# A change to a kernel

A Trainium2 kernel in Tile. Each change is traced through the code before it is run; then its result is given, and at the end why.

## The inputs

From the reference program:

~~~python
kernel_name = 'mk_metaformer_d2_conv_nchw128_67af74'
~~~

The reference program's inputs, by name, type and shape:

~~~text
x: float32 [4, 128, 128, 128]
L0_conv_w_off: float32 [18, 128, 3, 3]
L0_conv_w_conv: float32 [128, 128, 3, 3]
L0_ffn_router_w: float32 [128, 8]
L0_ffn_router_b: float32 [8]
L0_ffn_expert_w: float32 [8, 128, 128]
L0_ffn_expert_b: float32 [8, 128]
L1_conv_alphas: float32 [128, 128]
L1_conv_betas: float32 [128, 128]
L1_ffn_gate_w: float32 [64, 128]
L1_ffn_gate_b: float32 [64]
L1_ffn_weight1: float32 [64, 129, 512]
L1_ffn_weight2: float32 [64, 513, 128]
~~~

## The kernel

This version passes the check below. Parts that the changes do not touch are left out, as marked.

~~~python
from contextlib import ExitStack
import concourse.bass as bass
import concourse.tile as tile
from concourse import mybir
from concourse.masks import make_identity
from concourse._compat import with_exitstack
F32 = mybir.dt.float32
I32 = mybir.dt.int32
U32 = mybir.dt.uint32
AF = mybir.ActivationFunctionType
ALU = mybir.AluOpType
AX = mybir.AxisListType
PSUM = bass.MemoryType.PSUM
DRAM = bass.MemoryType.DRAM
P = 128
NB = 4
# ... lines 17 to 22 stand in the diff
TAPS = 9
EPS_C = 1e-6
EPS_T = 1e-5
RB = 8
# ... lines 27 to 36 stand in the diff
    def __init__(self, tc, engine):
        self.tc, self.engine = tc, engine
    def __getattr__(self, name):
        issue = getattr(self.engine, name)
        def issued(*args, **kwargs):
            return self.tc.keep_in_program_order(issue(*args, **kwargs))
        return issued
class Engines:
    def __init__(self, tc):
        nc = tc.nc
        self.tensor, self.vector = InOrder(tc, nc.tensor), InOrder(tc, nc.vector)
        self.scalar, self.gpsimd = InOrder(tc, nc.scalar), InOrder(tc, nc.gpsimd)
        self.sync = InOrder(tc, nc.sync)
class Turns:
    def __init__(self):
        self.slot = 0
        self.hop = 1
        self.jobs = []
        self.filled = {}
    def start(self, job, wait=0):
        self.jobs.append([job, self.slot + wait, False])
# ... lines 58 to 65 left out
    def steps(self):
        for one in self.jobs[:]:
            while one[1] <= self.slot and not one[2]:
# ... lines 69 to 81 left out
def row_groups():
    groups = []
# ... lines 84 to 88 left out
def runs_of(runs, first, step):
    if len({n for _, _, n in runs}) > 1:
        return [(slice(s, s + n), first(y, n)) for s, y, n in runs]
    (_, y, n), (_, z, _) = runs
    ap = first(y, n)
    dims = list(ap.ap)
    return [
        (
            slice(0, 2 * n),
            bass.AP(ap.tensor, ap.offset, [dims[0], [(z - y) * step, 2]] + dims[1:]),
        )
    ]
@with_exitstack
def metaformer_kernel(
    ctx: ExitStack,
    tc: tile.TileContext,
    x: bass.AP,
    w_off: bass.AP,
    w_conv: bass.AP,
    router_w: bass.AP,
    router_b: bass.AP,
    expert_w: bass.AP,
    expert_b: bass.AP,
    alphas: bass.AP,
    gate_w: bass.AP,
    gate_b: bass.AP,
    weight1: bass.AP,
    weight2: bass.AP,
    out: bass.AP,
):
    nc = tc.nc
    out_cm = out.rearrange("b c h w -> b c (h w)")
    const = ctx.enter_context(tc.tile_pool(name="const", bufs=1))
    dram = ctx.enter_context(tc.tile_pool(name="dram", bufs=1, space=DRAM))
    ident = const.tile([P, P], F32, name="ident")
    make_identity(nc, ident)
    eps_c = const.tile([P, 1], F32, name="eps_c")
# ... lines 126 to 135 stand in the diff
        nc.vector.reciprocal(r, r)
        return r
    def layernorm(pool, src, dst, n, eps, tag):
        st = pool.tile([P, n, 6], F32, name=f"{tag}_st", tag=f"{tag}_st")
        mv = pool.tile([P, n, 2], F32, name=f"{tag}_mv", tag=f"{tag}_mv")
        for i in range(n):
            nc.vector.bn_stats(st[:, i, :], src(i))
            nc.vector.bn_aggr(mv[:, i, :], st[:, i, :])
        r = rstd_of(pool, mv, n, eps, tag)
        nb = pool.tile([P, n], F32, name=f"{tag}_nb", tag=f"{tag}_nb")
        nc.vector.scalar_tensor_tensor(nb, mv[:, :, 0], -1.0, r, ALU.mult, ALU.mult)
        for i in range(n):
            nc.scalar.activation(
                dst(i), src(i), AF.Identity, bias=nb[:, i : i + 1], scale=r[:, i : i + 1]
            )
    with ExitStack() as main:
        wts = main.enter_context(tc.tile_pool(name="wts", bufs=1))
        pa = main.enter_context(tc.tile_pool(name="pa", bufs=2))
        pt = main.enter_context(tc.tile_pool(name="pt", bufs=1))
        pw = main.enter_context(tc.tile_pool(name="pw", bufs=2))
        pg = main.enter_context(tc.tile_pool(name="pg", bufs=AHEAD))
        pb = main.enter_context(tc.tile_pool(name="pb", bufs=2))
        p_x = main.enter_context(tc.tile_pool(name="p_x", bufs=BANKS, space=PSUM))
        p_s = main.enter_context(tc.tile_pool(name="p_s", bufs=1, space=PSUM))
        tabs = main.enter_context(tc.tile_pool(name="tabs", bufs=2, space=DRAM))
        def bank(shape, name):
            return p_x.tile(shape, F32, name=name, tag="bank")
        eng = Engines(tc)
# ... lines 164 to 166 left out
        class Image:
            def __init__(self, b):
                self.b = b
                self.table = tabs.tile([TW * TC, 2 * P], F32, name=f"table{b}", tag="table")
                self.grid = self.table.rearrange("(i j) e -> i j e", j=TC)
                self.index = pw.tile([P, P, TAPS], I32, name=f"index{b}", tag="index")
                self.weight = {}
                self.xc = {}
                self.z = {}
                self.tails = {}
                self.read = self.normed = self.continued = self.sent = 0
                self.offsets = self.placed = 0
                self.left = 0
            def load(self, t):
                self.xc[t] = pa.tile([P, RB, P], F32, name="xc", tag="xc")
                eng.sync.dma_start(
                    out=self.xc[t], in_=x[self.b, :, t * RB : (t + 1) * RB, :]
# ... lines 184 to 196 left out
        woff_sb = wts.tile([P, 3, 6 * TAPS], F32, name="woff_sb")
        nc.sync.dma_start(out=woff_sb, in_=w_off)
        wconv_sb = wts.tile([P, TAPS, P], F32, name="wconv_sb")
        nc.sync.dma_start(out=wconv_sb, in_=w_conv)
        rw_sb = wts.tile([P, E0], F32, name="rw_sb")
        nc.sync.dma_start(out=rw_sb, in_=router_w)
        rb_bc = wts.tile([P, E0], F32, name="rb_bc")
        nc.sync.dma_start(out=rb_bc, in_=router_b.unsqueeze(0).to_broadcast([P, E0]))
        ew_sb = wts.tile([P, E0, P], F32, name="ew_sb")
        nc.sync.dma_start(out=ew_sb, in_=expert_w.rearrange("e d c -> d e c"))
        eb_sb = wts.tile([4 * E0, 4, P], F32, name="eb_sb")
        nc.vector.memset(eb_sb, 0.0)
        for s in range(4):
            nc.sync.dma_start(out=eb_sb[s * E0 : (s + 1) * E0, s, :], in_=expert_b)
        zeros = wts.tile([P, 4 * P], F32, name="zeros")
        nc.vector.memset(zeros, 0.0)
        pads = [wts.tile([P, 4, P + 2], F32, name=f"pad{i}") for i in range(3)]
        for pad in pads:
# ... lines 215 to 224 stand in the diff
            nc.gpsimd.affine_select(
                out=flip,
                in_=flip,
                compare_op=ALU.not_equal,
                fill=1.0,
                base=base,
                pattern=[[1, P]],
                channel_multiplier=1,
            )
        by_i = wts.tile([P, CB, 3, 3], I32, name="by_i")
        nc.gpsimd.iota(by_i, pattern=[[1, CB], [1, 3], [0, 3]], base=0, channel_multiplier=0)
        by = wts.tile([P, CB, TAPS], F32, name="by")
        nc.vector.tensor_copy(by, by_i.rearrange("p y a b -> p y (a b)"))
        bx_i = wts.tile([P, 3, 3], I32, name="bx_i")
        nc.gpsimd.iota(bx_i, pattern=[[0, 3], [1, 3]], base=0, channel_multiplier=1)
        bx = wts.tile([P, TAPS], F32, name="bx")
        nc.vector.tensor_copy(bx, bx_i.rearrange("p a b -> p (a b)"))
        e_i = wts.tile([P, E0], I32, name="e_i")
        nc.gpsimd.iota(e_i, pattern=[[1, E0]], base=0, channel_multiplier=0)
        e_f = wts.tile([P, E0], F32, name="e_f")
# ... lines 245 to 251 left out
        def scales(pool, mv, n, eps, tag):
            r = pool.tile([P, n], F32, name=f"{tag}_rs", tag=f"{tag}_rs")
            eng.scalar.activation(r, mv[:, :, 1], AF.Sqrt, bias=eps)
            yield 1
            eng.vector.reciprocal(r, r)
# ... lines 257 to 265 left out
        def transposes(src, n, by=None):
            tr = bank([P, n, P], "tr")
# ... lines 268 to 281 left out
        def block(im, t):
# ... lines 283 to 298 left out
            def half(h):
                j = 2 * t + h
                yield FILL
                tr = transposes(lambda i: xc[:, 4 * h + i, :], 4)
# ... lines 303 to 318 left out
                tr = transposes(lambda i: ent[:, 1 + 4 * h + i, :], 4)
# ... lines 320 to 325 left out
                po = bank([6 * TAPS, 4, P], "po")
# ... lines 327 to 343 left out
                tr = bank([P, 4, 6 * TAPS], "tr")
# ... lines 345 to 378 left out
            pairs = ent[:, 0:2, :].rearrange("p i c -> p (i c)").unsqueeze(1)
            pairs = bass.AP(
# ... lines 381 to 387 left out
        def axis_of(pos, which):
            lo = pt.tile([P, CB, TAPS], F32, name=f"lo{which}", tag=f"lo{which}")
# ... lines 390 to 404 left out
        def positions(im, q):
            rows = slice(q * CB, (q + 1) * CB)
            z = im.z.pop(q).rearrange("p y (a o) -> p y a o", a=3)
            off = pt.tile([P, CB, 2 * TAPS], F32, name="off", tag="off")
            eng.vector.tensor_tensor(off, z[:, 0:CB, 0, :], z[:, 1 : CB + 1, 1, :], ALU.add)
            eng.vector.tensor_tensor(off, off, z[:, 2 : CB + 2, 2, :], ALU.add)
# ... lines 411 to 413 left out
            py = pt.tile([P, CB, TAPS], F32, name="py", tag="py")
            eng.vector.scalar_tensor_tensor(
                py, by, float(q * CB), off[:, :, :, 0], ALU.add, ALU.add
            )
            px = pt.tile([P, CB, TAPS], F32, name="px", tag="px")
            eng.vector.tensor_tensor(
                px, off[:, :, :, 1], bx.unsqueeze(1).to_broadcast([P, CB, TAPS]), ALU.add
# ... lines 421 to 423 left out
            xlo, wx = yield from axis_of(px, "x")
            eng.vector.scalar_tensor_tensor(xlo, ylo, float(TC), xlo, ALU.mult, ALU.add)
            eng.vector.tensor_copy(im.index[:, rows, :], xlo)
            im.weight[q] = pw.tile(
                [P, CB, TAPS, 4], F32, name=f"weight{im.b}_{q}", tag="weight", bufs=3 * P // CB // 2
            )
            for s in range(4):
                if s % 2 == 0:
                    yield 1
                eng.vector.tensor_tensor(
                    im.weight[q][:, :, :, s], wy[:, s % 2], wx[:, s // 2], ALU.mult
                )
            im.left -= 1
        def table_of(im, pitch):
            base = turns.slot
            im.left = P // RB + 1 + P // CB
            for t in range(P // RB + 1):
                while turns.slot < base + int(t * pitch):
# ... lines 442 to 449 stand in the diff
                for s, rows in runs_of(
                    self.runs,
                    lambda y, n: x[self.b, :, y : y + n, :].rearrange("c y x -> c (y x)"),
                    P,
                ):
                    eng.sync.dma_start(
                        out=self.xg[:, s, :].rearrange("p s x -> p (s x)"), in_=rows
                    )
            def weights(self, parity):
                self.w = spread[:, parity]
                for s, y, n in self.runs:
                    while n:
                        c = min(n, CB - y % CB)
                        w = self.im.weight[y // CB][:, y % CB : y % CB + c]
                        eng.scalar.copy(
                            self.w[:, s : s + c], w.rearrange("p y k s -> p y (k s)")
                        )
                        s, y, n = s + c, y + c, n - c
            def convolved(self, k0, sT):
                yield 1
                if k0 == 0:
                    eng.tensor.matmul(sums, lhsT=ident, rhs=self.xg, start=True, stop=False)
                for i in range(3):
                    eng.tensor.matmul(
                        sums,
                        lhsT=wconv_sb[:, k0 + i, :],
                        rhs=sT[:, i],
                        start=False,
                        stop=(k0 + i + 1 == TAPS),
                    )
                    if i < 2:
                        yield 1
                if k0 + 3 == TAPS:
                    yield turns.hop
                    yield from mixed(self)
        class Row:
            def __init__(self, group, s):
                self.group, self.s = group, s
                self.y = group.rows[s]
        class Chunk:
            def __init__(self, row, k0):
                self.row, self.k0 = row, k0
                self.shared = k0 > 0
            def gather(self):
                self.g = pg.tile([P, 3, 4, P], F32, name="g", tag="g")
                for i in range(3):
                    k = self.k0 + i
                    eng.gpsimd.indirect_dma_start(
                        out=self.g[:, i].rearrange("p s c -> p (s c)"),
                        out_offset=None,
                        in_=self.row.group.im.table,
                        in_offset=bass.IndirectOffsetOnAxis(
                            ap=self.row.group.im.index[:, self.row.y, k : k + 1], axis=0
                        ),
                    )
            def weighted(self):
                n = 2 if self.shared else 3
                gf = self.g[:, 0:n].rearrange("p k s c -> p (k s) c")
                w = self.row.group.w[:, self.row.s, 4 * self.k0 : 4 * (self.k0 + n)]
                eng.vector.tensor_tensor(
                    gf, gf, w.unsqueeze(2).to_broadcast(list(gf.shape)), ALU.mult
                )
            def weighted_too(self):
                g, y = self.g[:, 2], self.row.y
                w = self.row.group.im.weight[y // CB]
                for v in range(4):
                    eng.scalar.activation(
                        g[:, v, :], g[:, v, :], AF.Copy, scale=w[:, y % CB, self.k0 + 2, v : v + 1]
                    )
            def summed(self):
                self.tr = bank([P, 3, P], "trg")
                for i in range(3):
                    for v in range(4):
                        eng.tensor.matmul(
                            self.tr[:, i, :],
                            lhsT=self.g[:, i, v, :],
                            rhs=ident,
# ... lines 527 to 529 left out
                        )
            def moved(self):
                group, s = self.row.group, self.row.s
                if s == 0:
                    group.sT = pb.tile([P, 3, 4, P], F32, name="sT", tag="sT")
# ... lines 535 to 540 stand in the diff
            eng.scalar.copy(x1T, sums)
            yield 1
# ... lines 543 to 549 stand in the diff
            for s in range(4):
                if s == 2:
                    yield 1
                stats(pb, x1[:, s, :], mv[:, s, :], "b")
            yield FILL
            pl = bank([P, 4, E0], "pl")
# ... lines 556 to 558 left out
            rs = pb.tile([P, 4], F32, name="b_rs", tag="b_rs")
            eng.scalar.activation(rs, mv[:, :, 1], AF.Sqrt, bias=eps_t)
            yield turns.hop - 1
            eng.vector.reciprocal(rs, rs)
            rs_e = rs.unsqueeze(2).to_broadcast([P, 4, E0])
            lg = pb.tile([P, 4, E0], F32, name="lg", tag="lg")
            eng.vector.tensor_tensor(lg, pl, rs_e, ALU.mult)
            eng.vector.tensor_tensor(lg, lg, rb_bc.unsqueeze(1).to_broadcast([P, 4, E0]), ALU.add)
            yield 1
            m8 = pb.tile([P, 4, E0], F32, name="m8", tag="m8")
            i8 = pb.tile([P, 4, E0], U32, name="i8", tag="i8")
            for s in range(4):
                eng.vector.max(out=m8[:, s, :], in_=lg[:, s, :])
            share = pb.tile([P, 4, 2], F32, name="share", tag="share")
            e2 = pb.tile([P, 4], F32, name="e2", tag="e2")
# ... lines 574 to 579 stand in the diff
            eng.vector.tensor_copy(ix, i8[:, :, 0:2])
            yield 1
            eng.vector.tensor_scalar(share[:, :, 0], e2, 1.0, None, ALU.add)
            eng.vector.reciprocal(share[:, :, 0], share[:, :, 0])
            eng.vector.tensor_tensor(share[:, :, 1], e2, share[:, :, 0], ALU.mult)
            oh = pb.tile([P, 4, 2, E0], F32, name="oh", tag="oh")
            eng.vector.tensor_tensor(
                oh.rearrange("p s j e -> p (s j) e"),
                e_f.unsqueeze(1).to_broadcast([P, 8, E0]),
                ix.rearrange("p s j -> p (s j)").unsqueeze(2).to_broadcast([P, 8, E0]),
                ALU.is_equal,
            )
            yield 1
            eng.vector.tensor_tensor(
                oh.rearrange("p s j e -> p (s j) e"),
                oh.rearrange("p s j e -> p (s j) e"),
                share.rearrange("p s j -> p (s j)").unsqueeze(2).to_broadcast([P, 8, E0]),
                ALU.mult,
            )
            gate = pb.tile([P, 4, E0], F32, name="gate", tag="gate")
            eng.vector.tensor_tensor(gate, oh[:, :, 0, :], oh[:, :, 1, :], ALU.add)
            scaled = pb.tile([P, 4, E0], F32, name="scaled", tag="scaled")
            eng.vector.tensor_tensor(scaled, gate, rs_e, ALU.mult)
            yield 1
            yield FILL
            pg_t = bank([4 * E0, P], "pg_t")
            eng.tensor.transpose(pg_t, gate.rearrange("p s e -> p (s e)"), ident)
            yield turns.hop
            gT = pb.tile([4 * E0, P], F32, name="gT", tag="gT")
            eng.scalar.copy(gT, pg_t)
# ... lines 610 to 627 left out
            for n in range(9):
# ... lines 629 to 631 left out
                pe = filled.pop(0)[1]
                if n == 0:
                    eng.vector.tensor_tensor(x1, x1, pe, ALU.add)
                    continue
                s, h = (n - 1) // 2, (n - 1) % 2
                for e in range(4):
                    eng.vector.scalar_tensor_tensor(
                        x1[:, s, :],
                        pe[:, e, :],
                        scaled[:, s, 4 * h + e : 4 * h + e + 1],
                        x1[:, s, :],
                        ALU.mult,
                        ALU.add,
                    )
                if h == 1:
                    stats(pb, x1[:, s, :], mv[:, s, :], "c")
            yield 1
            rn = yield from scales(pb, mv, 4, eps_c, "c")
            yield 1
            xn1 = pb.tile([P, 4, P], F32, name="xn1", tag="xn1", bufs=1)
            normalise(lambda i: x1[:, i, :], lambda i: xn1[:, i, :], 4, rn)
            yield 1
            yield FILL
            tr = transposes(lambda i: xn1[:, i, :], 4, by=flip)
            yield turns.hop
            xfT = pb.tile([P, 4, P], F32, name="xfT", tag="xfT", bufs=1)
            eng.scalar.copy(xfT, tr)
            yield 1
            yield FILL
            ps = bank([P, 4, P], "ps")
            for s in range(4):
                eng.tensor.matmul(
# ... lines 664 to 670 stand in the diff
                if s % 2 == 0:
                    yield 1
                stats(pb, x2[:, s, :], mv[:, s, :], "d")
            yield 1
            rn = yield from scales(pb, mv, 4, eps_t, "d")
            for s, rows in runs_of(runs, lambda y, n: x2_cols(b)[:, y * P : (y + n) * P], P):
                eng.sync.dma_start(out=rows, in_=x2[:, s, :].rearrange("p s c -> p (s c)"))
            yield 1
            tn2 = pb.tile([P, 4, P], F32, name="tn2", tag="tn2", bufs=1)
            normalise(lambda i: x2[:, i, :], lambda i: tn2[:, i, :], 4, rn)
            yield 1
            yield FILL
            tr = transposes(lambda i: tn2[:, i, :], 4)
            yield turns.hop
            tn2T = pb.tile([P, 4, P], F32, name="tn2T", tag="tn2T", bufs=1)
# ... lines 686 to 702 stand in the diff
        images = {0: first}
        first.border()
        turns.start(table_of(first, pitch=5))
        while turns.jobs:
            turns.steps()
            turns.fills(0)
# ... lines 709 to 718 stand in the diff
                        for row in four:
                            chunk = Chunk(row, k0)
                            chunk.gather()
                            yield chunk
        source = in_turn()
        chunk = [next(source) for _ in range(AHEAD)]
        turns.hop = 2
        start = turns.slot + 2
        chunk[0].row.group.weights(0)
        n = -1
        while n < total + 3 or turns.jobs:
            turns.slot = start + n
            b, k = divmod(n, slots)
            if k == 0 and b + 1 < NB:
                images[b + 1] = Image(b + 1)
                images[b + 1].border()
                pitch = (slots - AHEAD - BLOCK) / (P // RB)
                turns.start(table_of(images[b + 1], pitch))
            if n + 1 < total:
                chunk[n + 1].weighted()
            if 0 <= n - 2 < total:
                chunk[n - 2].moved()
            turns.steps()
            if n >= 0 and n + 3 < total and (n + 3) % 12 == 0:
                chunk[n + 3].row.group.weights((n + 3) // 12 % 2)
            if n + 1 < total and chunk[n + 1].shared:
                chunk[n + 1].weighted_too()
            if 0 <= n < total:
                chunk[n].summed()
                turns.fill()
            turns.fills(0)
            if 0 <= n - 2 < total:
                chunk[n - 2] = None
# ... lines 752 to 946 stand in the diff
    from concourse.bass_utils import run_bass_kernel_spmd
    w_off = inputs["L0_conv_w_off"].transpose(1, 3, 2, 0).reshape(P, 3, 6 * TAPS)
    w_conv = inputs["L0_conv_w_conv"].transpose(1, 2, 3, 0).reshape(P, TAPS, P)
    given = {
        "x": inputs["x"],
# ... lines 952 to 958 left out
        "gate_w": inputs["L1_ffn_gate_w"].T,
        "gate_b": inputs["L1_ffn_gate_b"],
        "weight1": inputs["L1_ffn_weight1"],
        "weight2": inputs["L1_ffn_weight2"],
# ... lines 963 to 965 left out
    for name, a in given.items():
        a = np.ascontiguousarray(a)
        arrays[f"in_{name}"] = a
        args.append(
            nc.dram_tensor(
                f"in_{name}", a.shape, mybir.dt.from_np(a.dtype), kind="ExternalInput"
            ).ap()
        )
    args.append(nc.dram_tensor("out_0", (NB, P, P, P), F32, kind="ExternalOutput").ap())
# ... lines 975 to 978 left out
~~~

## The check

Each version is built for the chip and then run in the instruction-level simulator with its race detector on. The run must end, and the outputs must be finite and agree with the reference within bounds. A version can fail by a data race, a semaphore race, a deadlock, NaN or inf, wrong values, a read of memory that it has not written, or a refusal by the build. The simulator fills memory that was never written with NaN and refuses most reads of bytes that still belong to an earlier tile. Tile gives a tile its slot at its first write; tiles of one tag take their slots in the order in which the code first writes them, while other ready work may be reordered; a deadlock over slots is found when the kernel is built.

## Change 1, to the kernel above

~~~diff
--- before.py
+++ after.py
@@ -17,6 +17,7 @@
 NTOK = P * P
 E0 = 8
 E1 = 64
+RUNS = 64
 HID = 512
 NJ = HID // P
 TOPK = 8
@@ -27,10 +28,9 @@
 CB = 16
 TW = P + 1
 TC = P + 2
-AHEAD = 9
+AHEAD = 8
 BANKS = 6
 BLOCK = 64
-LOWEST = -3.0e38
 FILL = "fill"
 DONE = "done"
 class InOrder:
@@ -126,10 +126,14 @@
     nc.vector.memset(eps_c, EPS_C)
     eps_t = const.tile([P, 1], F32, name="eps_t")
     nc.vector.memset(eps_t, EPS_T)
-    x2_d = dram.tile([NB * NTOK, P], F32, name="x2_d")
-    log_d = [dram.tile([2 * E1, NTOK], F32, name=f"log_d{p}") for p in range(NB // 2)]
+    x2_d = [dram.tile([2 * NTOK, P], F32, name=f"x2_d{p}") for p in range(NB // 2)]
     def x2_cols(b):
-        return x2_d[b * NTOK : (b + 1) * NTOK, :].rearrange("(x y) c -> x (y c)", y=P)
+        half = x2_d[b // 2][b % 2 * NTOK : (b % 2 + 1) * NTOK, :]
+        return half.rearrange("(x y) c -> x (y c)", y=P)
+    best = [const.tile([P, RUNS, TOPK], F32, name=f"best{p}") for p in range(NB // 2)]
+    best_at = [const.tile([P, RUNS, TOPK], F32, name=f"best_at{p}") for p in range(NB // 2)]
+    nmax = [const.tile([P, P // 4], F32, name=f"nmax{p}") for p in range(NB // 2)]
+    esum = [const.tile([P, P // 4], F32, name=f"esum{p}") for p in range(NB // 2)]
     def rstd_of(pool, mv, n, eps, tag):
         r = pool.tile([P, n], F32, name=f"{tag}_rs", tag=f"{tag}_rs")
         nc.scalar.activation(r, mv[:, :, 1], AF.Sqrt, bias=eps)
@@ -215,10 +219,12 @@
             nc.vector.memset(pad, 0.0)
         aT_sb = wts.tile([P, P], F32, name="aT_sb")
         nc.sync.dma_start(out=aT_sb, in_=alphas)
-        gwT_sb = wts.tile([P, E1], F32, name="gwT_sb")
-        nc.sync.dma_start(out=gwT_sb, in_=gate_w)
-        gb_sb = wts.tile([E1, 1], F32, name="gb_sb")
-        nc.sync.dma_start(out=gb_sb, in_=gate_b.unsqueeze(1))
+        gwT_sb = wts.tile([P, 2, 2 * E1], F32, name="gwT_sb")
+        nc.vector.memset(gwT_sb, 0.0)
+        gb_sb = wts.tile([P, 1], F32, name="gb_sb")
+        for h in range(2):
+            nc.sync.dma_start(out=gwT_sb[:, h, h * E1 : (h + 1) * E1], in_=gate_w)
+            nc.sync.dma_start(out=gb_sb[h * E1 : (h + 1) * E1], in_=gate_b.unsqueeze(1))
         flip = wts.tile([P, P], F32, name="flip")
         nc.gpsimd.memset(flip, 0.0)
         for base in (0, -P):
@@ -442,8 +448,8 @@
                     yield 1
                 turns.start(block(im, t))
         class Group:
-            def __init__(self, im, rows, minus, runs):
-                self.im, self.b = im, im.b
+            def __init__(self, im, number, rows, minus, runs):
+                self.im, self.b, self.number = im, im.b, number
                 self.rows, self.minus, self.runs = rows, minus, runs
             def begin(self):
                 self.xg = pb.tile([P, 4, P], F32, name="xg", tag="xg")
@@ -535,6 +541,7 @@
                 eng.scalar.copy(group.sT[:, :, s, :], self.tr)
                 if s == 3:
                     turns.start(group.convolved(self.k0, group.sT))
+        exps = []
         def mixed(group):
             b, minus, runs = group.b, group.minus, group.runs
             x1T = pb.tile([P, 4, P], F32, name="x1T", tag="x1T", bufs=3)
@@ -543,7 +550,7 @@
             yield FILL
             tr = transposes(lambda i: x1T[:, i, :], 4)
             yield turns.hop
-            x1 = pb.tile([P, 4, P], F32, name="x1", tag="x1", bufs=6)
+            x1 = pb.tile([P, 4, P], F32, name="x1", tag="x1", bufs=5)
             eng.scalar.copy(x1, tr)
             yield 1
             mv = stats_tile(pb, 4, "b")
@@ -574,6 +581,7 @@
             eng.vector.tensor_tensor(e2, m8[:, :, 1], m8[:, :, 0], ALU.subtract)
             yield 1
             eng.scalar.activation(e2, e2, AF.Exp)
+            exponentials()
             for s in range(4):
                 eng.vector.max_index(out=i8[:, s, :], in_max=m8[:, s, :], in_values=lg[:, s, :])
             ix = pb.tile([P, 4, 2], F32, name="ix", tag="ix")
@@ -664,7 +672,7 @@
                     ps[:, s, :], lhsT=xfT[:, minus[s], :], rhs=aT_sb, start=True, stop=True
                 )
             yield turns.hop
-            x2 = pb.tile([P, 4, P], F32, name="x2", tag="x2", bufs=3)
+            x2 = pb.tile([P, 4, P], F32, name="x2", tag="x2", bufs=2)
             eng.vector.tensor_tensor(x2, ps, x1, ALU.add)
             mv = stats_tile(pb, 4, "d")
             for s in range(4):
@@ -686,17 +694,34 @@
             eng.scalar.copy(tn2T, tr)
             yield 1
             yield FILL
-            pq = bank([E1, 4, P], "pq")
-            eng.tensor.matmul(pq, lhsT=gwT_sb, rhs=tn2T, start=True, stop=True)
+            p, h = divmod(b, 2)
+            half = slice(h * E1, (h + 1) * E1)
+            pq = bank([P, 4, P], "pq")
+            eng.tensor.matmul(pq, lhsT=gwT_sb[:, h, :], rhs=tn2T, start=True, stop=True)
             yield turns.hop
-            lq = pb.tile([E1, 4, P], F32, name="lq", tag="lq", bufs=1)
-            eng.scalar.activation(lq, pq, AF.Identity, bias=gb_sb)
-            yield 1
-            h = (b % 2) * E1
-            for s, rows in runs_of(
-                runs, lambda y, n: log_d[b // 2][h : h + E1, y * P : (y + n) * P], P
-            ):
-                eng.sync.dma_start(out=rows, in_=lq[:, s, :].rearrange("p s c -> p (s c)"))
+            lq = pb.tile([P, 4, P], F32, name="lq", tag="lq")
+            eng.scalar.activation(lq[half], pq[half], AF.Identity, bias=gb_sb[half])
+            yield 1
+            tops = [best[p][half, (y + 1) // 2, :] for _, y, _ in runs]
+            at = pb.tile([P, 2, TOPK], U32, name="at", tag="at")
+            for i, (s, y, n) in enumerate(runs):
+                run = lq[half, s : s + n, :].rearrange("p s c -> p (s c)")
+                eng.vector.max(out=tops[i], in_=run)
+                eng.vector.max_index(out=at[half, i, :], in_max=tops[i], in_values=run)
+            yield 1
+            g = slice(group.number, group.number + 1)
+            for i, (s, y, n) in enumerate(runs):
+                to = best_at[p][half, (y + 1) // 2, :]
+                eng.vector.tensor_copy(to, at[half, i, :])
+                eng.vector.tensor_scalar(to, to, float(y * P), None, ALU.add)
+            low = nmax[p][half, g]
+            eng.vector.tensor_tensor(low, tops[0][:, 0:1], tops[1][:, 0:1], ALU.max)
+            eng.vector.tensor_scalar(low, low, -1.0, None, ALU.mult)
+            exps.append((lq[half], low, esum[p][half, g]))
+        def exponentials():
+            while exps:
+                logits, low, total = exps.pop(0)
+                eng.scalar.activation(logits, logits, AF.Exp, bias=low, accum_out=total)
         groups = row_groups()
         slots = len(groups) * 12
         total = NB * slots
@@ -709,10 +734,10 @@
             turns.slot += 1
         def in_turn():
             for b in range(NB):
-                for rows_of, minus, runs in groups:
+                for number, (rows_of, minus, runs) in enumerate(groups):
                     if b in images and images[b].left:
                         raise ValueError("a table is late")
-                    group = Group(images[b], rows_of, minus, runs)
+                    group = Group(images[b], number, rows_of, minus, runs)
                     group.begin()
                     four = [Row(group, s) for s in range(4)]
                     for k0 in range(0, TAPS, 3):
@@ -752,195 +777,246 @@
             if 0 <= n and len(chunk) < total:
                 chunk.append(next(source))
             n += 1
-    keep = ctx.enter_context(tc.tile_pool(name="keep", bufs=1))
-    chosen = []
-    inv_sum = []
-    poolT = keep.tile([P, E1, NB], F32, name="poolT")
-    with ExitStack() as top:
-        big = top.enter_context(tc.tile_pool(name="big", bufs=1))
-        sm = top.enter_context(tc.tile_pool(name="sm", bufs=1))
-        p_k = top.enter_context(tc.tile_pool(name="p_k", bufs=2, space=PSUM))
-        for p in range(NB // 2):
-            lo = keep.tile([P, NTOK], F32, name=f"chosen{p}")
-            for h in range(4):
-                c = slice(h * NTOK // 4, (h + 1) * NTOK // 4)
-                nc.sync.dma_start(out=lo[:, c], in_=log_d[p][:, c])
-            m8 = sm.tile([P, TOPK], F32, name="km8", tag="km8")
-            nc.vector.max(out=m8, in_=lo)
-            i8 = sm.tile([P, TOPK], U32, name="ki8", tag="ki8")
-            nc.vector.max_index(out=i8, in_max=m8, in_values=lo)
-            rest = big.tile([P, NTOK], F32, name="rest", tag="rest")
-            nc.vector.match_replace(
-                out=rest, in_to_replace=m8, in_values=lo, imm_value=LOWEST
-            )
-            nc.vector.tensor_tensor(rest, rest, lo, ALU.not_equal)
-            nmax = sm.tile([P, 1], F32, name="nmax", tag="nmax")
-            nc.vector.tensor_scalar(nmax, m8[:, 0:1], -1.0, None, ALU.mult)
-            tot = sm.tile([P, 1], F32, name="tot", tag="tot")
-            nc.scalar.activation(lo, lo, AF.Exp, bias=nmax, accum_out=tot)
-            nc.vector.tensor_tensor(lo, lo, rest, ALU.mult)
-            inv = keep.tile([P, 1], F32, name=f"inv{p}")
-            nc.vector.reciprocal(inv, tot)
-            chosen.append(lo)
-            inv_sum.append(inv)
-            val = sm.tile([P, TOPK], F32, name="val", tag="val")
-            nc.scalar.activation(val, m8, AF.Exp, bias=nmax)
-            nc.vector.tensor_scalar(val, val, inv, None, ALU.mult)
-            base = sm.tile([P, 1], F32, name="base", tag="base")
-            for h in range(2):
-                nc.vector.memset(base[h * E1 : (h + 1) * E1], float((2 * p + h) * NTOK))
-            fi = sm.tile([P, TOPK], F32, name="fi", tag="fi")
-            nc.vector.tensor_copy(fi, i8)
-            fy = sm.tile([P, TOPK], F32, name="fy", tag="fy")
-            ly = sm.tile([P, TOPK], F32, name="ly", tag="ly")
-            iy = sm.tile([P, TOPK], I32, name="iy", tag="iy")
-            nc.vector.tensor_scalar(fy, fi, 1.0 / P, None, ALU.mult)
+        exponentials()
+    tail = ctx.enter_context(tc.tile_pool(name="tail", bufs=1))
+    p_t = ctx.enter_context(tc.tile_pool(name="p_t", bufs=3, space=PSUM))
+    def spare(shape, name):
+        return p_t.tile(shape, F32, name=name, tag="spare")
+    poolT = tail.tile([P, E1, 32], F32, name="poolT")
+    nc.vector.memset(poolT, 0.0)
+    iota_i = tail.tile([P, RUNS * TOPK], I32, name="iota_i")
+    nc.gpsimd.iota(iota_i, pattern=[[1, RUNS * TOPK]], base=0, channel_multiplier=0)
+    iota = tail.tile([P, RUNS * TOPK], F32, name="iota")
+    nc.vector.tensor_copy(iota, iota_i)
+    b1 = tail.tile([E1, HID], F32, name="b1")
+    nc.scalar.dma_start(out=b1, in_=weight1[:, P, :])
+    b2 = tail.tile([E1, P], F32, name="b2")
+    nc.scalar.dma_start(out=b2, in_=weight2[:, HID, :])
+    b1T = tail.tile([P, E1, NJ], F32, name="b1T")
+    for j in range(NJ):
+        pbt = spare([P, E1], "pbt")
+        nc.tensor.transpose(pbt, b1[:, j * P : (j + 1) * P], ident[:E1, :E1])
+        nc.vector.tensor_copy(b1T[:, :, j], pbt)
+    b2T = tail.tile([P, E1], F32, name="b2T")
+    pbt = spare([P, E1], "pbt")
+    nc.tensor.transpose(pbt, b2, ident[:E1, :E1])
+    nc.vector.tensor_copy(b2T, pbt)
+    class Pair:
+        def tile(self, shape, name, dtype=F32):
+            return tail.tile(shape, dtype, name=f"{name}{self.p}")
+        def __init__(self, p):
+            self.p = p
+            found = best[p].rearrange("p r k -> p (r k)")
+            m8 = self.tile([P, TOPK], "m8")
+            nc.vector.max(out=m8, in_=found)
+            i8 = self.tile([P, TOPK], "i8", U32)
+            nc.vector.max_index(out=i8, in_max=m8, in_values=found)
+            place = self.tile([P, TOPK], "place")
+            nc.vector.tensor_copy(place, i8)
+            self.token = self.tile([P, TOPK], "token")
+            for k in range(TOPK):
+                junk = tail.tile([P, RUNS * TOPK], F32, name="junk", tag="junk", bufs=2)
+                nc.vector.scalar_tensor_tensor(
+                    junk,
+                    iota,
+                    place[:, k : k + 1],
+                    best_at[p].rearrange("p r k -> p (r k)"),
+                    ALU.is_equal,
+                    ALU.mult,
+                    accum_out=self.token[:, k : k + 1],
+                )
+            fy, ly = self.tile([P, TOPK], "fy"), self.tile([P, TOPK], "ly")
+            iy = self.tile([P, TOPK], "iy", I32)
+            row = self.token
+            nc.vector.tensor_scalar(fy, row, 1.0 / P, None, ALU.mult)
             nc.vector.tensor_copy(iy, fy)
             nc.vector.tensor_copy(ly, iy)
             nc.vector.tensor_tensor(fy, ly, fy, ALU.is_gt)
             nc.vector.tensor_tensor(ly, ly, fy, ALU.subtract)
-            nc.vector.scalar_tensor_tensor(fi, ly, -float(P), fi, ALU.mult, ALU.add)
-            nc.vector.scalar_tensor_tensor(fi, fi, float(P), ly, ALU.mult, ALU.add)
-            nc.vector.tensor_scalar(fi, fi, base, None, ALU.add)
-            gi = sm.tile([P, TOPK], I32, name="gi", tag="gi")
-            nc.vector.tensor_copy(gi, fi)
-            tok = sm.tile([P, TOPK, P], F32, name="tok", tag="tok")
+            nc.vector.scalar_tensor_tensor(row, ly, -float(P), row, ALU.mult, ALU.add)
+            nc.vector.scalar_tensor_tensor(row, row, float(P), ly, ALU.mult, ALU.add)
+            nc.vector.tensor_scalar(row[E1:P], row[E1:P], float(NTOK), None, ALU.add)
+            self.index = self.tile([P, TOPK], "index", I32)
+            nc.vector.tensor_copy(self.index, row)
+            self.tok = self.tile([P, TOPK, P], "tok")
             for k in range(TOPK):
                 nc.gpsimd.indirect_dma_start(
-                    out=tok[:, k, :],
+                    out=self.tok[:, k, :],
                     out_offset=None,
-                    in_=x2_d,
-                    in_offset=bass.IndirectOffsetOnAxis(ap=gi[:, k : k + 1], axis=0),
-                )
-            layernorm(sm, lambda i: tok[:, i, :], lambda i: tok[:, i, :], TOPK, eps_t, "k")
+                    in_=x2_d[p],
+                    in_offset=bass.IndirectOffsetOnAxis(ap=self.index[:, k : k + 1], axis=0),
+                )
+            low = self.tile([P, 1], "low")
+            nc.vector.tensor_scalar(low, m8[:, 0:1], -1.0, None, ALU.mult)
+            ex = self.tile([P, P // 4], "ex")
+            nc.scalar.activation(ex, nmax[p], AF.Exp, scale=-1.0, bias=low)
+            self.val = self.tile([P, TOPK], "val")
+            nc.scalar.activation(self.val, m8, AF.Exp, bias=low)
+            tot = self.tile([P, 1], "tot")
+            nc.vector.tensor_tensor(ex, ex, esum[p], ALU.mult)
+            nc.vector.tensor_reduce(tot, ex, AX.X, ALU.add)
+            nc.vector.reciprocal(tot, tot)
+            nc.vector.tensor_scalar(self.val, self.val, tot, None, ALU.mult)
+        def pool(self):
+            tn = tail.tile([P, TOPK, P], F32, name="tn", tag="tn")
+            layernorm(
+                tail, lambda i: self.tok[:, i, :], lambda i: tn[:, i, :], TOPK, eps_t, f"k{self.p}"
+            )
             nc.vector.tensor_tensor(
-                tok, tok, val.unsqueeze(2).to_broadcast([P, TOPK, P]), ALU.mult
-            )
-            pooled = sm.tile([P, P], F32, name="pooled", tag="pooled")
-            nc.vector.tensor_reduce(pooled, tok.rearrange("p k c -> p c k"), AX.X, ALU.add)
-            pk = p_k.tile([P, 2, E1], F32, name="pk", tag="pk")
+                tn, tn, self.val.unsqueeze(2).to_broadcast([P, TOPK, P]), ALU.mult
+            )
+            pooled = self.tile([P, P], "pooled")
+            nc.vector.tensor_reduce(pooled, tn.rearrange("p k c -> p c k"), AX.X, ALU.add)
+            pk = spare([P, 2, E1], "pk")
             nc.tensor.transpose(pk.rearrange("p b e -> p (b e)"), pooled, ident)
             nc.scalar.copy(
-                poolT[:, :, 2 * p : 2 * p + 2], pk.rearrange("p b e -> p e b")
-            )
-    outT = keep.tile([P, NB, E1], F32, name="outT")
-    with ExitStack() as ffn:
-        wp = ffn.enter_context(tc.tile_pool(name="wp", bufs=2))
-        fp = ffn.enter_context(tc.tile_pool(name="fp", bufs=1))
-        p_h = ffn.enter_context(tc.tile_pool(name="p_h", bufs=2, space=PSUM))
-        p_o = ffn.enter_context(tc.tile_pool(name="p_o", bufs=1, space=PSUM))
-        p_b = ffn.enter_context(tc.tile_pool(name="p_b", bufs=2, space=PSUM))
-        b1 = fp.tile([E1, HID], F32, name="b1")
-        nc.scalar.dma_start(out=b1, in_=weight1[:, P, :])
-        b2 = fp.tile([E1, P], F32, name="b2")
-        nc.scalar.dma_start(out=b2, in_=weight2[:, HID, :])
-        b1T = fp.tile([P, E1, NJ], F32, name="b1T")
-        for j in range(NJ):
-            pbt = p_b.tile([P, E1], F32, name="pbt", tag="pbt")
-            nc.tensor.transpose(pbt, b1[:, j * P : (j + 1) * P], ident[:E1, :E1])
-            nc.vector.tensor_copy(b1T[:, :, j], pbt)
-        b2T = fp.tile([P, E1], F32, name="b2T")
-        pbt = p_b.tile([P, E1], F32, name="pbt", tag="pbt")
-        nc.tensor.transpose(pbt, b2, ident[:E1, :E1])
-        nc.vector.tensor_copy(b2T, pbt)
-        EC = 4
-        po = p_o.tile([P, E1, NB], F32, name="po2", tag="po2")
-        for c in range(E1 // EC):
-            ce = slice(c * EC, (c + 1) * EC)
-            w1 = wp.tile([P, EC, HID], F32, name="w1", tag="w1")
-            nc.sync.dma_start(out=w1, in_=weight1[ce, 0:P, :].rearrange("e d h -> d e h"))
-            w2 = wp.tile([P, EC, NJ, P], F32, name="w2", tag="w2")
-            for e in range(EC):
-                nc.scalar.dma_start(
-                    out=w2[:, e],
-                    in_=weight2[c * EC + e, 0:HID, :].rearrange("(j p) o -> p j o", p=P),
-                )
-            ph = p_h.tile([P, EC, NJ, NB], F32, name="ph", tag="ph")
-            for e in range(EC):
-                for j in range(NJ):
+                poolT[:, :, 2 * self.p : 2 * self.p + 2], pk.rearrange("p b e -> p e b")
+            )
+            self.share = self.tile([P, TOPK, P], "share")
+        def equal(self, k):
+            wide = tail.tile([P, P], F32, name="wide", tag="wide", bufs=2)
+            nc.vector.tensor_copy(wide, self.token[:, k : k + 1].to_broadcast([P, P]))
+            along = spare([P, P], "along")
+            nc.tensor.transpose(along, wide, ident)
+            same = tail.tile([P, P, TOPK], F32, name="same", tag="same", bufs=2)
+            nc.vector.tensor_tensor(
+                same,
+                along.unsqueeze(2).to_broadcast([P, P, TOPK]),
+                self.token.unsqueeze(1).to_broadcast([P, P, TOPK]),
+                ALU.is_equal,
+            )
+            nc.vector.tensor_tensor(
+                same, same, self.val.unsqueeze(1).to_broadcast([P, P, TOPK]), ALU.mult
+            )
+            nc.vector.tensor_reduce(self.share[:, k, :], same, AX.X, ALU.add)
+        def give(self, outT):
+            px = spare([P, P], "px")
+            nc.tensor.transpose(
+                px, outT[:, 2 * self.p : 2 * self.p + 2, :].rearrange("p b e -> p (b e)"), ident
+            )
+            outs = self.tile([P, P], "outs")
+            nc.scalar.copy(outs, px)
+            for h in range(2):
+                four = spare([P, 4, P], "four")
+                for k in range(4):
                     nc.tensor.matmul(
-                        ph[:, e, j, :],
-                        lhsT=w1[:, e, j * P : (j + 1) * P],
-                        rhs=poolT[:, c * EC + e, :],
+                        four[:, k, :],
+                        lhsT=self.share[:, 4 * h + k, :],
+                        rhs=outs,
                         start=True,
                         stop=True,
                     )
-            hb = wp.tile([P, EC * NJ, NB], F32, name="hb", tag="hb")
+                to = self.tok[:, 4 * h : 4 * h + 4, :]
+                nc.vector.tensor_tensor(to, to, four, ALU.add)
+            for k in range(TOPK):
+                nc.gpsimd.indirect_dma_start(
+                    out=x2_d[self.p],
+                    out_offset=bass.IndirectOffsetOnAxis(ap=self.index[:, k : k + 1], axis=0),
+                    in_=self.tok[:, k, :],
+                    in_offset=None,
+                )
+    pairs = [Pair(p) for p in range(NB // 2)]
+    for pair in pairs:
+        pair.pool()
+    outT = tail.tile([P, NB, E1], F32, name="outT")
+    EC = 4
+    with ExitStack() as ffn:
+        wp = ffn.enter_context(tc.tile_pool(name="wp", bufs=4))
+        fp = ffn.enter_context(tc.tile_pool(name="fp", bufs=2))
+        p_h = ffn.enter_context(tc.tile_pool(name="p_h", bufs=2, space=PSUM))
+        p_o = ffn.enter_context(tc.tile_pool(name="p_o", bufs=1, space=PSUM))
+        po = p_o.tile([P, E1, NB], F32, name="po2")
+        chunks = [slice(c * EC, (c + 1) * EC) for c in range(E1 // EC)]
+        hidden, units, second = {}, {}, {}
+        def first_layer(c):
+            w1 = wp.tile([P, EC, HID], F32, name="w1", tag="w1")
+            nc.sync.dma_start(out=w1, in_=weight1[chunks[c], 0:P, :].rearrange("e d h -> d e h"))
+            second[c] = wp.tile([P, EC, NJ, P], F32, name="w2", tag="w2")
+            for e in range(EC):
+                nc.sync.dma_start(
+                    out=second[c][:, e],
+                    in_=weight2[c * EC + e, 0:HID, :].rearrange("(j p) o -> p j o", p=P),
+                )
+            ph = p_h.tile([P, HID], F32, name="ph", tag="ph")
+            for e in range(EC):
+                nc.tensor.matmul(
+                    ph[32 * e : 32 * e + 32, :],
+                    lhsT=poolT[:, c * EC + e, :],
+                    rhs=w1[:, e, :],
+                    start=True,
+                    stop=True,
+                )
+            hidden[c] = fp.tile([P, HID], F32, name="hidden", tag="hidden")
+            nc.scalar.copy(hidden[c], ph)
+        def transposed(c):
+            h = hidden.pop(c)
+            tr = p_h.tile([P, NJ, EC, 32], F32, name="trh", tag="trh")
+            for j in range(NJ):
+                nc.tensor.transpose(
+                    tr[:, j].rearrange("p e z -> p (e z)"), h[:, j * P : (j + 1) * P], ident
+                )
+            units[c] = fp.tile([P, NJ, EC, NB], F32, name="units", tag="units")
             nc.vector.tensor_tensor(
-                hb,
-                ph.rearrange("p e j b -> p (e j) b"),
-                b1T[:, ce, :]
-                .rearrange("p e j -> p (e j)")
-                .unsqueeze(2)
-                .to_broadcast([P, EC * NJ, NB]),
+                units[c],
+                tr[:, :, :, 0:NB],
+                b1T[:, chunks[c], :]
+                .rearrange("p e j -> p j e")
+                .unsqueeze(3)
+                .to_broadcast([P, NJ, EC, NB]),
                 ALU.add,
             )
-            nc.scalar.activation(hb, hb, AF.Gelu)
+            nc.scalar.activation(units[c], units[c], AF.Gelu)
+        def second_layer(c):
+            u, w2 = units.pop(c), second.pop(c)
             for e in range(EC):
                 for j in range(NJ):
                     nc.tensor.matmul(
                         po[:, c * EC + e, :],
                         lhsT=w2[:, e, j, :],
-                        rhs=hb[:, e * NJ + j, :],
+                        rhs=u[:, j, e, :],
                         start=(j == 0),
                         stop=(j == NJ - 1),
                     )
+        for c in range(len(chunks) + 2):
+            if c < len(chunks):
+                first_layer(c)
+            if 0 <= c - 1 < len(chunks):
+                transposed(c - 1)
+            if c < len(chunks):
+                pairs[c // TOPK].equal(c % TOPK)
+            if c >= 2:
+                second_layer(c - 2)
         nc.vector.tensor_tensor(
             outT.rearrange("p b e -> p e b"),
             po,
             b2T.unsqueeze(2).to_broadcast([P, E1, NB]),
             ALU.add,
         )
+    for pair in pairs:
+        pair.give(outT)
     with ExitStack() as fin:
-        fi = fin.enter_context(tc.tile_pool(name="fin", bufs=3))
-        fo = fin.enter_context(tc.tile_pool(name="fo", bufs=1))
+        fi = fin.enter_context(tc.tile_pool(name="fin", bufs=4))
         p_f = fin.enter_context(tc.tile_pool(name="p_f", bufs=4, space=PSUM))
-        for p in range(NB // 2):
-            px = p_f.tile([P, P], F32, name="px2", tag="pf")
-            nc.tensor.transpose(
-                px, outT[:, 2 * p : 2 * p + 2, :].rearrange("p b e -> p (b e)"), ident
-            )
-            for h in range(2):
-                b = 2 * p + h
-                mine = fo.tile([P, P], F32, name=f"mine{b}")
-                nc.vector.memset(mine, 0.0)
-                part = slice(h * E1, (h + 1) * E1)
-                nc.vector.tensor_scalar(
-                    mine[part], px[part], inv_sum[p][part], None, ALU.mult
-                )
-                for t in range(P // RB):
-                    xt = fi.tile([P, RB, P], F32, name="xt", tag="xt")
-                    nc.sync.dma_start(
-                        out=xt.rearrange("p y c -> p (y c)"),
-                        in_=x2_cols(b)[:, t * RB * P : (t + 1) * RB * P],
-                    )
-                    ob = fi.tile([P, RB, P], F32, name="ob", tag="ob")
-                    for g in range(RB // 4):
-                        c0 = (t * RB + 4 * g) * P
-                        pf = p_f.tile([P, 4, P], F32, name="pf", tag="pf")
-                        nc.tensor.matmul(
-                            pf,
-                            lhsT=mine,
-                            rhs=chosen[p][:, c0 : c0 + 4 * P],
-                            start=True,
-                            stop=False,
-                        )
-                        for i in range(4):
-                            nc.tensor.matmul(
-                                pf[:, i, :],
-                                lhsT=xt[:, 4 * g + i, :],
-                                rhs=ident,
-                                start=False,
-                                stop=(i == 3),
-                            )
-                        if g % 2 == 0:
-                            nc.vector.tensor_copy(ob[:, 4 * g : 4 * g + 4, :], pf)
-                        else:
-                            nc.scalar.copy(ob[:, 4 * g : 4 * g + 4, :], pf)
-                    nc.scalar.dma_start(
-                        out=out_cm[b, :, t * RB * P : (t + 1) * RB * P],
-                        in_=ob.rearrange("p y x -> p (y x)"),
-                    )
+        for b in range(NB):
+            for t in range(P // RB):
+                xt = fi.tile([P, RB, P], F32, name="xt", tag="xt")
+                nc.sync.dma_start(
+                    out=xt.rearrange("p y c -> p (y c)"),
+                    in_=x2_cols(b)[:, t * RB * P : (t + 1) * RB * P],
+                )
+                ob = fi.tile([P, RB, P], F32, name="ob", tag="ob")
+                for g in range(RB // 4):
+                    pf = p_f.tile([P, 4, P], F32, name="pf", tag="pf")
+                    for i in range(4):
+                        nc.tensor.transpose(pf[:, i, :], xt[:, 4 * g + i, :], ident)
+                    if g % 2 == 0:
+                        nc.vector.tensor_copy(ob[:, 4 * g : 4 * g + 4, :], pf)
+                    else:
+                        nc.scalar.copy(ob[:, 4 * g : 4 * g + 4, :], pf)
+                nc.scalar.dma_start(
+                    out=out_cm[b, :, t * RB * P : (t + 1) * RB * P],
+                    in_=ob.rearrange("p y x -> p (y x)"),
+                )
 def kernel(**inputs):
     import numpy as np
     import concourse.bacc as bacc
~~~

### Trace

1. Hunks, in order.
 - Constants: `RUNS = 64`, `AHEAD` 9→8 (tag `g`, pool `pg`), `LOWEST` dropped.
 - Const: `x2_d` becomes two DRAM tiles of [32768,128]; new `best`, `best_at` [P,64,8], `nmax`, `esum` [P,32], one of each per pair.
 - Weights: `gwT_sb` [P,2,128], zero-padded; `gb_sb` [P,1].
 - `Group` gains `number`. `mixed`: `x1` bufs 6→5, `x2` 3→2, `lq` 1→2, new `at`, `pq` on 128 partitions, per-run top 8, deferred `Exp`.
 - Tail: class `Pair`, gather, pooling, equality matrices, scatter into `x2_d`; FFN with M=32 column tiles and transposes; final pass is transpose only.

2. `AHEAD`. The chunk appended at the end of trip n is n+8, which takes the `g` slot of chunk n. `chunk[n].summed()` was issued earlier in that same trip, so the slot's last reader precedes the new gather. The table deadline: with 32 groups, slots = 384 and pitch = (384-8-64)/16 = 19.5. Block 16 starts at 312 and 64 later is 376; chunk 384 is asked for at n = 376. The old figures are 311+64 = 375 and n = 375. The margin is equal.

3. Do the run indices cover `best`? `row_groups` is left out. The flip matrix has ones where p+x is 0 or 128, so rows pair as y with 128-y. `runs_of` allows two runs of equal or unequal length. That fits groups {1,2,126,127} … {61,62,66,67} and {0,63,64,65}. Then (y+1)//2 gives 1..31 for y = 1..61, 63..33 for y = 126..66, 0 for y = 0 and 32 for y = 63. All 64 are hit once, in rising y, so ties keep their old order. `number` runs 0..31, matching the 32 columns of `nmax` and `esum`; both halves are filled by b%2 = 0 and 1.

4. `pq`. For h=1 `gwT_sb[:,1,:]` is zero in columns 0..63 and the gate in 64..127, so logits land on partitions 64..127. The memset precedes the two DMAs, and both halves of `gb_sb` are loaded. N is 512, one bank. `lq[half]`, `pq[half]`, `gb_sb[half]` all start at 0 or 64. Later reads stay in `half`, so the unwritten half is never read.

5. Can the deferred `Exp` deadlock on `lq`? `exps.append` comes about two slots after the write of `lq`. Another `mixed` starts every 12 slots and calls `exponentials()` once, so the `Exp` is issued about 14 slots after the write. The third `lq` comes at 24 slots, later in scalar program order. At the end no third tile follows and `exponentials()` after the loop drains the list. `max` and `max_index` read `lq` before the in-place `Exp`, and Tile orders that WAR. No cycle.

6. `x1` with 5 slots allows 60 slots of life. The printed yields from `x1` to `x2 = ps + x1`, with a slot for each FILL: about 14 up to `gT`, some 9 to 18 for the nine `filled` pops (lines 610-631 left out), about 11 after. Near 45, below 60. `x2` lives about 5 slots against 24.

7. Space in `main`: +8192 (`best`, `best_at`), +512, +768 (`gwT_sb`), +2048 (`lq`), +128 (`at`); minus 6144 (`g`), 2048, 2048. Net about +1.4 KiB. The total cannot be formed, as tiles are left out. Tail: fixed tiles about 55 KiB, `wp` 4*16384 = 64 KiB, `fp` under 5 KiB: fits. PSUM: `spare` 3, `ph` 2, `trh` 2, `po2` 1 = 8 banks exactly; in the last part 3+4 = 7.

8. Group softmax. `low` = -max of the group, `esum` = sum exp(l - max_g). `ex = exp(-nmax + low)` = exp(max_g - M), multiplied by `esum` and summed: the right total. `accum_out=total` is [64,1] and is written on each half. `val` = exp(m8-M)/tot.

9. Tokens. `best_at` = index in the run + y*128, in float below 2^24. `place` from `max_index` over 512 entries; `(iota == place) * best_at` keeps a single term, so a summing `accum_out` yields the token. The Trainium skill does not say which operation folds this accumulator; with a sum it is exact. Then ly = y, and row = x*128+y, matching "(x y) c". Upper experts get +16384 in a tile of 32768 rows. In bounds.

10. Is `tok` preserved for the later add? `layernorm` writes `tn`, and reads `self.tok`. Yes. `pooled` transposes into `pk` [P,2,E1], then into columns 2p, 2p+1 of `poolT`; columns 4..31 hold the memset zero.

11. FFN, c=0: `ph[32e:32e+32]` comes from M=32, N=512, four column quadrants of one bank, all 128 partitions written before `scalar.copy`. These are all TensorE writes from one row tile, K=128; `first_mm` clears its own quadrant only. `trh` [P,4,4,32] is 2 KiB. `units` takes z 0..3 plus `b1T` rearranged to p j e with zero stride on b: three free dims, which the skill's three-3-D-pattern tensor_tensor holds, since partitions sit outside the pairs. One PSUM input only. The second layer reads `u[:, j, e, :]` and `w2[:, e, j, :]`, consistent. Trips: c=0 first layer only; c=2 runs first 2, transposed 1, second 0; c=17 runs second 15. Live: `w2` 3 of 4, `units` 2 of 2, `hidden` 2 of 2. `transposed(c+1)` writes `units` c+1 while c is unread, but its slot is that of c-1, already consumed.

12. `po` accumulates j=0..3 contiguously per expert; each `start` clears bits of finished columns only, data stays.

13. `equal`: `along[i,j]` = token[j,k]; `same` compares with token[i,kk] and weights by val[i,kk]; `share[i,k,j]` is expert i's weight for slot (j,k). The +16384 keeps the two images apart. Every k of both pairs is produced by c = 0..15. `same` and `wide` have 2 slots, read promptly. `four` = share^T outs, with `outs` rows (b e) matching the partitions of `token`. Good; `along` is the single PSUM operand.

14. Scatter with duplicates: the DMA page (GPSIMD indirect scatter) says a repeated row keeps one writer's data. Does that lose a contribution? No: each duplicate holds the same `tok` row and the full sum over all experts, with the same operands in the same order, so identical bytes. The eight DMAs write the same DRAM tile and are ordered by Tile; both gathers finished before `tok` was read. The final loads of `x2_cols(b)` read that tile, a RAW that Tile tracks.

15. Final pass: `transpose(pf[:, i, :], xt[:, 4g+i, :])` gives c by x for row y, matching out_cm's h w order. The residual is in `x2_d`, the chosen tokens already corrected.

16. Weighing. No certain fault was met. The remaining doubts are the fold of `accum_out` in `scalar_tensor_tensor`, duplicate rows inside one scatter, and the main-pool space. The riskiest new access is the scatter into `x2_d`; it is closed by `share` summing every matching expert, with the later loads on the same tile. The forecast is a pass.

Verdict before the run: it passes the check (chance of passing: 79 in 100).

### Result

The version deadlocked.

~~~text
DeadlockException: Deadlock detected!
Tile w1_78313 (needed by I-78314, InstDMACopy from kernel.py::933) is waiting for a slot of tag 'w1' (without tag= or offset=, a tile's tag is its name) of pool 'wp' (bufs=4); all of that tag's slots are held by w1_78169, w1_78191, w1_78221, w1_78267.
Tile w2_78315 (needed by I-78316, InstDMACopy from kernel.py::936) is waiting for a slot of tag 'w2' (without tag= or offset=, a tile's tag is its name) of pool 'wp' (bufs=4); all of that tag's slots are held by w2_78171, w2_78193, w2_78223, w2_78269.
Tile lq_77825 (needed by I-77826, InstActivation from kernel.py::42) is waiting for a slot of tag 'lq' (without tag= or offset=, a tile's tag is its name) of pool 'pb' (bufs=2); all of that tag's slots are held by lq_77586, lq_77720.
If the tiles on a line above must be live at the same time, raise bufs= for their tag or give some of them another tag.
  line 1051, in kernel: with tile.TileContext(nc) as tc:
~~~

## Trying a fix

The lq line is the root: lq_77825 needs a slot while lq_77586 and lq_77720 hold both. Each is freed only after its deferred `Exp`, which change 1 issues from `exponentials()` at the early `e2` step of a later `mixed`. A new `mixed` starts every 12 slots, but `lq` comes some 50 slots after that step. Once the last group has passed it, several groups still write `lq`, and nothing drains `exps` until the call after the loop. Step 5's "no third tile follows" overlooks them. The third Identity stands ahead of the freeing `Exp` in scalar program order: a cycle. The w1 line (w1_78313) and w2 line (w2_78315) are likely followers, since FFN matmuls need `poolT`. A repair must drain between `lq` writes; doing so before each write also serves the last groups, without a larger buffer.

~~~diff
--- before.py
+++ after.py
@@ -700,4 +700,5 @@
             eng.tensor.matmul(pq, lhsT=gwT_sb[:, h, :], rhs=tn2T, start=True, stop=True)
             yield turns.hop
+            exponentials()
             lq = pb.tile([P, 4, P], F32, name="lq", tag="lq")
             eng.scalar.activation(lq[half], pq[half], AF.Identity, bias=gb_sb[half])
~~~

Groups reach `lq` about 12 slots apart and append to `exps` two yields after the write. The new call therefore puts the previous group's `Exp` ahead of the next Identity, so two slots suffice, in the last groups too. No space is added, and the pop prevents a second `Exp`. The dependencies stay forward. The remaining risk lies in the tail, which the deadlock kept from running: the `accum_out` fold, the column tiles and the scatter. Chance of passing: 82 in 100.

The patched version passed the check.

The pass confirms that the added drain breaks the cycle over `lq`; the patched version was not run on a chip. The patch cures the fault and keeps two slots. It gives up only the deferral of an `Exp` still pending at the next `lq`. "some 50 slots" leaned on left-out lines: the printed yields give 25, before the nine pops and FILL waits. "A repair must drain between `lq` writes" is too strong: enough slots would also do.

## Why change 1 failed

The deciding rule comes from the check's text and the code: an in-order release has to precede the write that needs its slot. `keep_in_program_order` fixes that order on the scalar engine. Before the change `lq` had a single slot, but its last readers were the `dma_start` calls of the same `mixed`, one yield after the write, so no release depended on a later group.

On a chip. The build stops while the instructions are being ordered, so no program exists and nothing reaches a chip.

The trace in hindsight. Step 5 went wrong: "At the end no third tile follows and `exponentials()` after the loop drains the list." It treated the calls as continuing every 12 slots beside the writes. It never compared the place of the call inside `mixed`, early, with that of `lq`, near the end.

Step 6 already held a useful estimate, about 45 slots from `x1` to `x2`, so several groups are in flight when the last one passes its `e2` `Exp`. Adding the printed yields after `exponentials()` at `turns.hop = 2` gives 25 before counting the nine pops, more than two spacings of 12. At least three `lq` writes therefore follow the last call inside a `mixed`. Step 16's "No certain fault was met" rests on step 5. The patched version puts a call ahead of each of those writes.

To carry over. When a tile's last reader is deferred to a call made by a later job in a software pipeline, run the drain by hand: at each new write of the tag, count the earlier tiles whose last reader has not yet been issued, and keep that count below the tag's `bufs`, with in-order engines taken in program order. Do this also for the writes that follow the last such call, where no later job is left to release a slot.
